# A change to a kernel

A Trainium2 kernel in Tile. Each change is traced through the code before it is run; then its result is given, and at the end why.

## The inputs

From the reference program:

~~~python
kernel_name = 'mk_decoder_preln_d1_seqx_r4_39f440'
~~~

The reference program's inputs, by name, type and shape:

~~~text
x: float32 [16, 128, 256]
ctx_1024: float32 [16, 128, 256]
L0_attn_W_qkv: float32 [256, 768]
L0_attn_W_proj: float32 [256, 256]
L0_attn_b_proj: float32 [256]
L0_attn_lambda_q1: float32 [8]
L0_attn_lambda_k1: float32 [8]
L0_attn_lambda_q2: float32 [8]
L0_attn_lambda_k2: float32 [8]
L0_attn_subln_w: float32 [16]
L0_xattn_Wq: float32 [256, 256]
L0_xattn_bq: float32 [256]
L0_xattn_Wk: float32 [256, 256]
L0_xattn_bk: float32 [256]
L0_xattn_Wv: float32 [256, 256]
L0_xattn_bv: float32 [256]
L0_xattn_Wf: float32 [256, 256]
L0_xattn_bf: float32 [256]
L0_ffn_router_w: float32 [256, 16]
L0_ffn_expert_bias: float32 [16]
L0_ffn_shared_w1: float32 [1, 256, 1024]
L0_ffn_shared_w2: float32 [1, 256, 1024]
L0_ffn_shared_w3: float32 [1, 1024, 256]
L0_ffn_routed_w1: float32 [16, 256, 256]
L0_ffn_routed_w2: float32 [16, 256, 256]
L0_ffn_routed_w3: float32 [16, 256, 256]
~~~

## The kernel

This version passes the check below. Parts that the changes do not touch are left out, as marked.

~~~python
import math
from contextlib import ExitStack
import concourse.bass as bass
import concourse.tile as tile
from concourse import mybir
from concourse.masks import make_identity
from concourse._compat import with_exitstack
F32 = mybir.dt.float32
AF = mybir.ActivationFunctionType
ALU = mybir.AluOpType
AX = mybir.AxisListType
PSUM = bass.MemoryType.PSUM
P = 128
D = 256
NC_ = D // P
B = 16
GB = 4
NG = B // GB
GT = GB * P
H = 16
HD = 8
VD = 2 * HD
NE = 16
RH = 256
NS = 4
NTILE = 2 * B + NE - 1
NSLOT = NTILE * P
NFEW = 2 * B + 4
EPS = 1e-5
LAMBDA_INIT = 0.8 - 0.6 * math.exp(-0.3 * 12)
TEMPERATURE = 8.0
OS = 2.0**-40
SS_LIMIT = 2.0**48
O_CLAMP = 2.0**30
# ... lines 35 to 65 left out
):
    nc = tc.nc
    const = ctx.enter_context(tc.tile_pool(name="const", bufs=1))
    ps = ctx.enter_context(tc.tile_pool(name="banks", bufs=8, space=PSUM))
    sctx = ctx.enter_context(ExitStack())
    share = sctx.enter_context(tc.tile_pool(name="ab_work", bufs=2))
    actx = ctx.enter_context(ExitStack())
    work = actx.enter_context(tc.tile_pool(name="a_work", bufs=2))
    qbs, kbs, k3s, vs = [], [], [], []
    for n in range(2):
        for name, tiles, shape in (
            ("kb", kbs, [P, NC_, 4, GT]), ("qb", qbs, [P, 2 * 4, GT]),
            ("v", vs, [P, GB, H, 32]), ("k3", k3s, [P, 3, GT]),
        ):
            pool = work if n else share
            tiles.append(pool.tile(shape, F32, tag=f"{name}{n}", name=f"{name}{n}", bufs=1))
    aconst = actx.enter_context(tc.tile_pool(name="a_const", bufs=1))
    def cons(shape, name, pool=const):
        return pool.tile(shape, F32, tag=name, name=name)
    def tokens(ap, g):
        return ap[g * GB : (g + 1) * GB].rearrange("b p d -> p b d")
# ... lines 87 to 94 left out
    for g in range(NG):
        xs.append(cons([P, GB, D], f"x{g}"))
    for b in range(GB):
        nc.sync.dma_start(out=xs[0][:, b, :], in_=x[b])
# ... lines 99 to 101 left out
    mhalf = cons([P, 1], "mhalf")
    nc.gpsimd.memset(mhalf, -0.5)
    def statistics(pool, xg, parts=1):
        mv = pool.tile([P, GB, 2], F32, tag="ln_mv", name="ln_mv")
        rs = pool.tile([P, GB], F32, tag="ln_rs", name="ln_rs")
        for b in range(GB):
            st = pool.tile([P, 6], F32, tag="ln_st", name="ln_st", bufs=2)
            nc.vector.bn_stats(st, xg[:, b, :])
            nc.vector.bn_aggr(mv[:, b, :], st)
            if b == GB - 1:
                nc.vector.tensor_scalar(rs, mv[:, :, 1], EPS, None, ALU.add)
                nc.gpsimd.tensor_tensor(rs, rs, mhalf.to_broadcast([P, GB]), ALU.pow)
            if (b + 1) % (GB // parts) == 0:
                yield mv, rs
    def normalize(xg, xn, mv, rs):
        for b in range(GB):
            last = nc.vector.tensor_scalar(
                xn[:, b, :], xg[:, b, :], mv[:, b, 0:1], rs[:, b : b + 1],
                ALU.subtract, ALU.mult,
            )
        return last
    def layernorm(pool, xg, xn):
        return normalize(xg, xn, *next(statistics(pool, xg)))
    def bank(shape, name):
        return ps.tile(shape, F32, tag="ps", name=name)
    def transposed(src, dst, both=False):
        for c in range(NC_):
            pt = bank([P, GB, P], "pt")
            for b in range(GB):
                nc.tensor.transpose(pt[:, b, :], src[:, b, c * P : (c + 1) * P], ident)
            pf = pt.rearrange("p b t -> p (b t)")
            if c == 0 or both:
                nc.scalar.copy(dst[:, c, :], pf)
            else:
                nc.vector.tensor_copy(dst[:, c, :], pf)
    NM = 4 * NC_
    dram = ctx.enter_context(tc.tile_pool(name="slots", bufs=1, space=bass.MemoryType.DRAM))
    xd = dram.tile([NSLOT, D], F32, tag="xd", name="xd")
    yd = dram.tile([NSLOT, D], F32, tag="yd", name="yd")
    pin = tc.keep_in_program_order
    ORDERED = (nc.tensor.engine, nc.vector.engine, nc.scalar.engine, nc.gpsimd.engine)
    def traced():
        return len(nc.cur_bb.bb.instructions)
    def in_order(start, engines):
        last = {}
        for i in nc.cur_bb.bb.instructions[start:]:
            if i.engine in engines:
                if i.engine in last:
                    tc.add_manual_dep(
                        i, last[i.engine].name,
                        mybir.DependencyInfo(
                            mybir.DependencyClass.NoSync, mybir.DependencyReason.DATA
                        ),
                        reason="the order of the text",
                    )
                last[i.engine] = i
    def load(out, in_):
        pin(nc.sync.dma_start(out=out, in_=in_))
    def load_small(out, in_):
        pin(nc.gpsimd.dma_start(out=out, in_=in_))
    def row(ap, n, name, pool=const):
        t = cons([P, n], name, pool)
        load(out=t, in_=ap.partition_broadcast(P))
        return t
    with actx:
# ... lines 167 to 170 left out
        )
        nc.gpsimd.memset(k3s[0], 1.0)
        nc.gpsimd.memset(zeros, 0.0)
        def blank_values(n):
            nc.gpsimd.memset(vs[n], 0.0)
            nc.gpsimd.memset(vs[n][:, :, :, VD : VD + 1], 1.0)
        wqk = aconst.tile([P, NC_, 2, D], F32, tag="wqk", name="wqk")
        def weights_ordered(n):
            for c in range(NC_):
                nc.scalar.copy(
                    wqk[:, c, n, :].rearrange("p (t d j) -> p t d j", d=HD, j=4),
                    wqkv[:, c, n * D : (n + 1) * D].rearrange(
                        "p (t j d) -> p t d j", d=HD, j=4
                    ),
                )
        def normed_tile():
            return share.tile([P, GB, D], F32, tag="xn", name="xn", bufs=1)
        def biased(g):
            pin(nc.gpsimd.tensor_tensor(
                xs[g], xs[g], bproj_r.unsqueeze(1).to_broadcast([P, GB, D]), ALU.add
            ))
        def turns(g, xn):
            xnT = share.tile([P, NC_, GT], F32, tag="xnT", name="xnT", bufs=1)
            transposed(xn, xnT, both=True)
            qT = share.tile([P, NC_, GT], F32, tag="qT", name="qT")
            kT = share.tile([P, NC_, GT], F32, tag="kT", name="kT")
            return xnT, (qT, kT)
        def project(g, xnT, qk, n, e, at=0):
# ... lines 199 to 204 left out
            dst = qk[n]
            nc.scalar.activation(dst[:, e, at:], pp, AF.Copy, scale=1.0 if n else HD**-0.5)
            kb, qb = kbs[g % 2], qbs[g % 2]
            if n and g == 0:
                apart(e, pp, at, GT)
            elif n:
                for j in range(4):
                    nc.sync.dma_start(out=kb[j::4, e, j, :], in_=dst[j::4, e, :])
            else:
                for j in range(4):
                    m = 4 * e + j
                    nc.sync.dma_start(out=qb[m % 3 + 1 :: 4, m, :], in_=dst[j::4, e, :])
        def apart(e, pp, at, to):
            n = to - at
            nc.vector.tensor_tensor(
                kbs[0][:, e, :, at:to], pp.unsqueeze(1).to_broadcast([P, 4, n]),
                own.unsqueeze(2).to_broadcast([P, 4, n]), ALU.mult,
            )
        def keys_by_key(g, kT, e):
            for j in range(4):
                k, r = divmod(4 * e + j, 3)
                nc.sync.dma_start(out=k3s[g % 2][r + 1 :: 4, k, :], in_=kT[j::4, e, :])
# ... lines 227 to 255 left out
        def maxima_rows(b, nm):
            g, i = divmod(b, GB)
            pn = bank([4 * NM, P], "pn")
            nc.tensor.transpose(pn, nm, ident)
            nr = work.tile([4 * NM, P], F32, tag="nr", name="nr")
            nc.scalar.copy(nr, pn)
            for t in range(4):
                nc.sync.dma_start(
                    out=qbs[g % 2][32 * t : 32 * t + 1, :, i * P : (i + 1) * P],
                    in_=nr[NM * t : NM * t + NM, :],
                )
        def probabilities(b, k):
# ... lines 268 to 271 left out
            for t in range(4):
                rows = slice(32 * t, 32 * t + 32)
                pk = bank([P, n, P], "pk")
                nc.tensor.matmul(
                    pk, lhsT=k3s[g % 2][rows, k, i * P : (i + 1) * P],
                    rhs=qbs[g % 2][rows, heads, i * P : (i + 1) * P],
                    start=True, stop=True,
                )
                pr = work.tile([P, 3, P], F32, tag="pr", name="pr", bufs=18)
                nc.scalar.activation(pr[:, 0:n, :], pk, AF.Exp)
                prs.append(pr)
            return prs
        def weigh(b, c, prs):
# ... lines 285 to 295 left out
            ot = work.tile([P, 4, P], F32, tag="ot", name="ot", bufs=2)
            nc.scalar.copy(ot, po)
            return ot
        def averaged(ot, a):
            pt = bank([P, H, 32], "pt")
            by = pt.rearrange("p (t j) d -> p j t d", j=4)
            for j in range(4):
                nc.tensor.transpose(by[:, j], ot[:, j, :], ident)
            rec = work.tile([P, H], F32, tag="rec", name="rec")
            nc.vector.reciprocal(rec, pt[:, :, VD])
            nc.vector.scalar_tensor_tensor(
                a, pt[:, :, 0:VD], OS,
                rec.unsqueeze(2).to_broadcast([P, H, VD]), ALU.mult, ALU.mult,
            )
        def difference(a):
            o = work.tile([P, H, VD], F32, tag="o", name="o")
            nc.vector.scalar_tensor_tensor(o, a[:, 1], neglam, a[:, 0], ALU.mult, ALU.add)
            nc.vector.tensor_scalar(o, o, O_CLAMP, -O_CLAMP, ALU.min, ALU.max)
            sq = work.tile([P, H, VD], F32, tag="sq", name="sq")
            nc.gpsimd.tensor_tensor(sq, o, o, ALU.mult)
            return o, sq
        def scales(o, sq):
            ss = work.tile([P, H], F32, tag="ss", name="ss")
            tc.keep_in_program_order(nc.vector.tensor_reduce(ss, sq, AX.X, ALU.add))
            rms = work.tile([P, H], F32, tag="rms", name="rms")
            nc.vector.tensor_scalar(rms, ss, 1.0 / VD, EPS * OS * OS, ALU.mult, ALU.add)
            nc.gpsimd.tensor_tensor(rms, rms, mhalf.to_broadcast([P, H]), ALU.pow)
            return o, ss, rms
        def normed(o, ss, rms):
            tc.keep_in_program_order(
                nc.vector.scalar_tensor_tensor(rms, ss, SS_LIMIT, rms, ALU.is_lt, ALU.mult)
            )
            nc.gpsimd.tensor_tensor(
                o, o, rms.unsqueeze(2).to_broadcast([P, H, VD]), ALU.mult
            )
            return o
        def output_turned(o):
            of = o.rearrange("p h d -> p (h d)")
            pt = bank([P, NC_, P], "pot")
            for c in range(NC_):
                nc.tensor.transpose(pt[:, c, :], of[:, c * P : (c + 1) * P], ident)
            oT = work.tile([P, NC_, P], F32, tag="oT", name="oT")
            nc.scalar.copy(oT, pt)
            return oT
        def output(b, oT):
            g, i = divmod(b, GB)
            py = bank([P, D], "py")
            for c in range(NC_):
                nc.tensor.matmul(
                    py, lhsT=oT[:, c, :], rhs=wproj[:, c, :],
                    start=(c == 0), stop=(c == NC_ - 1),
                )
            nc.vector.tensor_tensor(xs[g][:, i, :], py, xs[g][:, i, :], ALU.add)
        xn_next = normed_tile()
        xnT = share.tile([P, NC_, GT], F32, tag="xnT", name="xnT", bufs=1)
        first = tuple(
            share.tile([P, NC_, GT], F32, tag=name, name=name) for name in ("qT", "kT")
        )
        def first_normed(bs):
            mv = share.tile([P, GB, 2], F32, tag="ln_mv", name="ln_mv")
            rs = share.tile([P, GB], F32, tag="ln_rs", name="ln_rs")
            for b in bs:
                st = share.tile([P, 6], F32, tag="ln_st", name="ln_st", bufs=2)
# ... lines 359 to 361 left out
            nc.vector.tensor_scalar(rs[:, part], mv[:, part, 1], EPS, None, ALU.add)
            nc.gpsimd.tensor_tensor(
                rs[:, part], rs[:, part], mhalf.to_broadcast([P, len(bs)]), ALU.pow
            )
            yield
            for b in bs:
                last = nc.vector.tensor_scalar(
                    xn_next[:, b, :], xs[0][:, b, :], mv[:, b, 0:1], rs[:, b : b + 1],
                    ALU.subtract, ALU.mult,
                )
            yield last
        others = first_normed([1, 2, 3])
        for _ in first_normed([0]):
            pass
        weights_ordered(1)
        weights_ordered(0)
        idle = bank([P, P], "idle")
        for _ in range(10):
# ... lines 380 to 383 left out
        nc.scalar.copy(xnT[:, :, 0:P], pt)
        next(others)
        for n in (1, 0):
            pp = bank([P, NC_, P], "pp")
            for e in range(NC_):
                for c in range(NC_):
                    nc.tensor.matmul(
                        pp[:, e, :], lhsT=wqk[:, c, n, e * P : (e + 1) * P],
                        rhs=xnT[:, c, 0:P], start=(c == 0), stop=(c == NC_ - 1),
                    )
            if n:
                for e in range(NC_):
                    apart(e, pp[:, e, :], 0, P)
                last_xn = next(others)
                kp = pp
            else:
                nc.scalar.activation(first[0][:, :, 0:P], pp, AF.Copy, scale=HD**-0.5)
        nc.scalar.copy(first[1][:, :, 0:P], kp)
        def first_turns():
            for c in range(NC_):
                pt = bank([P, GB - 1, P], "pt")
                for b in range(1, GB):
                    nc.tensor.transpose(
                        pt[:, b - 1, :], xn_next[:, b, c * P : (c + 1) * P], ident
                    )
                nc.scalar.copy(xnT[:, c, P:].rearrange("p (b t) -> p b t", b=GB - 1), pt)
        fill = nc.gpsimd.memset(qbs[0], 0.0)
        tc.add_manual_dep(
            fill.ins, last_xn.ins.name,
            mybir.DependencyInfo(mybir.DependencyClass.Sync, mybir.DependencyReason.DATA),
            reason="the fills leave the tokens' normalization alone",
        )
        blank_values(0)
        bproj_r = row(b_proj, D, "bproj_r", aconst)
        lam_in = cons([P, 4, HD], "lam_in")
        wproj = cons([P, NC_, D], "wproj", aconst)
        wcol = cons([P, 1], "wcol")
        ones = cons([P, P], "ones")
        nc.gpsimd.memset(ones, 1.0)
        lprod = cons([P, 2, HD], "lprod")
        lsum = cons([P, 2], "lsum")
        lexp = cons([P, 2], "lexp")
        neglam = cons([P, 1], "neglam")
        def lambdas():
            pin(nc.vector.tensor_tensor(lprod, lam_in[:, 0::2, :], lam_in[:, 1::2, :], ALU.mult))
            nc.vector.tensor_reduce(lsum, lprod, AX.X, ALU.add)
            nc.scalar.activation(lexp, lsum, AF.Exp)
            nc.vector.tensor_tensor(neglam, lexp[:, 1:2], lexp[:, 0:1], ALU.subtract)
            nc.vector.tensor_scalar(neglam, neglam, LAMBDA_INIT, None, ALU.subtract)
        def projection():
            pin(nc.vector.tensor_scalar(wcol, wcol, 1.0 - LAMBDA_INIT, None, ALU.mult))
            nc.vector.tensor_scalar(wproj, wproj, wcol, None, ALU.mult)
        def other_half():
            nc.gpsimd.memset(k3s[1], 1.0)
            for c in range(NC_):
                nc.scalar.copy(
                    kbs[1][:, c].rearrange("p j n -> p (j n)"),
                    zeros[:, 0:1].to_broadcast([P, 4 * GT]),
                )
            nc.gpsimd.memset(qbs[1], 0.0)
            blank_values(1)
        lower = cons([P, P], "lower")
        eidx = cons([P, NE], "eidx")
        carry = cons([P, NE, B], "carry")
        tstart = cons([P, NTILE], "tstart")
        def routing_constants():
            nc.gpsimd.memset(lower, 1.0)
            nc.gpsimd.affine_select(
                out=lower, in_=lower, pattern=[[1, P]], compare_op=ALU.is_gt, fill=0.0,
                base=0, channel_multiplier=-1,
            )
            nc.gpsimd.iota(
                eidx, pattern=[[1, NE]], base=-NE, channel_multiplier=0,
                allow_small_or_imprecise_dtypes=True,
            )
            nc.gpsimd.memset(carry, 1.0)
            nc.gpsimd.memset(carry[:, :, 0:1], 0.0)
            nc.gpsimd.iota(
                tstart, pattern=[[P, NTILE]], base=0, channel_multiplier=0,
                allow_small_or_imprecise_dtypes=True,
            )
        ebias_r = cons([P, NE], "ebias_r")
        rw = cons([P, NC_, 32], "rw")
        nc.gpsimd.memset(rw, 0.0)
        def small_loads(b):
            if b == 2:
                for n, ap in enumerate((lq1, lk1, lq2, lk2)):
                    load_small(out=lam_in[:, n, :], in_=ap.partition_broadcast(P))
                for n in range(P // VD):
                    load_small(
                        out=wcol[n * VD : (n + 1) * VD, :],
                        in_=subln_w.rearrange("(p o) -> p o", o=1),
                    )
            elif b == 5:
                load_small(out=ebias_r, in_=expert_bias.partition_broadcast(P))
                load_small(out=rw[:, :, 0:NE], in_=router_w.rearrange("(c p) e -> p c e", p=P))
        later = {k: [] for k in range(1, 9)}
        later[1].append((xs[2], tokens(x, 2)))
        later[2].append((wproj, w_proj.rearrange("(c p) e -> p c e", p=P)))
        later[3].append((xs[3], tokens(x, 3)))
        for k in range(0, NTILE, 4):
            n = min(4, NTILE - k)
            later[4 + k // 12].append((
                xd[k * P : (k + n) * P, :].rearrange("(p r) d -> p (r d)", p=P),
                zeros[:, 0 : n * D],
            ))
        for k in range(NFEW, NTILE, 4):
            n = min(4, NTILE - k)
            later[8].append((
                yd[k * P : (k + n) * P, :].rearrange("(p r) d -> p (r d)", p=P),
                zeros[:, 0 : n * D],
            ))
        class cross:
            pass
        def part(shape):
            n = math.prod(shape[1:])
            t = cross.rest[:, cross.taken : cross.taken + n]
            cross.taken += n
            if len(shape) == 3:
                t = t.rearrange("p (a b) -> p a b", a=shape[1])
            return t
        def s_tile(shape, tag, name):
            return share.tile(shape, F32, tag=tag, name=name, bufs=1)
        def cross_contexts():
            ctx_all = s_tile([P, B, D], "kb0", "ctx")
            cross.ctxs = [ctx_all[:, g * GB : (g + 1) * GB, :] for g in range(NG)]
            for g in range(NG):
                load(out=cross.ctxs[g], in_=tokens(ctx_in, g))
        def cross_rest():
            cross.pr = s_tile([P, 3, GB, P], "k30", "x_pr")
            cross.rest, cross.taken = s_tile([P, 16 * D], "qb0", "x_rest"), 0
            cross.cT, cross.mixT = part([P, NC_, GT]), part([P, NC_, GT])
            cross.wv, cross.wvf = part([P, NC_, D]), part([P, NC_, D])
            cross.bvb, cross.bf = part([P, NC_, P]), part([P, D])
            cross.bq, cross.bk, cross.bv = part([P, NC_]), part([P, NC_]), part([P, NC_])
        def cross_weights():
            xw_all = s_tile([P, 4, NC_, D], "v0", "xw")
            cross.xw = {name: xw_all[:, n] for n, name in enumerate("qkvf")}
            def load_w(name, ap):
                load(out=cross.xw[name], in_=ap.rearrange("(c p) e -> p c e", p=P))
            load_w("q", wqT)
            load_w("k", wkT)
            with nc.allow_non_contiguous_dma(reason="small bias vectors, a value a partition"):
                for t, ap in ((cross.bq, bq), (cross.bk, bk), (cross.bv, bv)):
                    load(out=t, in_=ap.rearrange("(c p) -> p c", p=P))
# ... lines 529 to 531 left out
        def value_weights_turned():
# ... lines 533 to 540 left out
            for m in range(NC_):
                nc.vector.tensor_scalar(
                    cross.bvb[:, m, :], ones, cross.bv[:, m : m + 1], None, ALU.mult
                )
        def value_weights():
# ... lines 546 to 553 left out
            nc.vector.tensor_copy(wvf, pw)
            pb = bank([P, D], "pvb")
            for m in range(NC_):
                nc.tensor.matmul(
                    pb, lhsT=cross.bvb[:, m, :], rhs=xw["f"][:, m, :],
                    start=(m == 0), stop=(m == NC_ - 1),
                )
            nc.vector.tensor_tensor(cross.bf, pb, cross.bf, ALU.add)
        soft = {}
        class ln:
            pass
        def cross_stats(g):
            ln.x = next(statistics(share, xs[g]))
        def cross_normed(g):
            cross.xn = normed_tile()
            normalize(xs[g], cross.xn, *ln.x)
        def turned(g):
            xg, cg = xs[g], cross.ctxs[g]
            cross.xnT = share.tile([P, NC_, GT], F32, tag="xnT", name="xnT", bufs=1)
            transposed(cg, cross.cT)
            transposed(cross.xn, cross.xnT)
            nc.gpsimd.tensor_tensor(xg, xg, cg, ALU.add)
        def projected(w, from_t):
            dst = share.tile([P, NC_, GT], F32, tag=f"{w}T", name=f"{w}T")
            for e in range(NC_):
# ... lines 579 to 584 left out
                if w == "q":
                    nc.vector.tensor_scalar(
                        dst[:, e, :], pp, cross.bq[:, e : e + 1], 1.0 / TEMPERATURE,
                        ALU.add, ALU.mult,
                    )
                else:
                    nc.scalar.activation(
                        dst[:, e, :], pp, AF.Identity, bias=cross.bk[:, e : e + 1]
                    )
            return dst
        def scored(g, qT, kT):
# ... lines 596 to 603 left out
            nmax = share.tile([P, GB], F32, tag="nmax", name="nmax")
            nc.vector.tensor_reduce(nmax, psc, AX.X, ALU.max, negate=True)
            pr = cross.pr[:, g % 2]
            den = share.tile([P, GB], F32, tag="den", name="den")
# ... lines 608 to 612 left out
            rec = share.tile([P, GB], F32, tag="xrec", name="rec")
            nc.vector.reciprocal(rec, den)
            return pr, rec
        def by_key(pr):
            ppt = bank([P, GB, P], "ppt")
            for b in range(GB):
                nc.tensor.transpose(ppt[:, b, :], pr[:, b, :], ident)
            prT = cross.pr[:, 2]
            nc.vector.tensor_copy(prT, ppt)
            return prT
        def mixed(g, prT):
            for e in range(NC_):
                pc = bank([P, GB, P], "pc")
                for b in range(GB):
                    nc.tensor.matmul(
                        pc[:, b, :], lhsT=cross.ctxs[g][:, b, e * P : (e + 1) * P],
                        rhs=prT[:, b, :], start=True, stop=True,
                    )
                nc.scalar.copy(cross.mixT[:, e, :], pc.rearrange("p b t -> p (b t)"))
        def finished(g, rec):
            pre = cross.ctxs[g]
            for b2 in range(GB // 2):
# ... lines 635 to 642 left out
                for i in range(2):
                    b = 2 * b2 + i
                    nc.vector.scalar_tensor_tensor(
                        pre[:, b, :], pf[:, i, :], rec[:, b : b + 1], cross.bf,
                        ALU.mult, ALU.add,
                    )
        def gelu(g):
            pre = cross.ctxs[g]
            nc.scalar.activation(pre, pre, AF.Gelu)
            adds = nc.gpsimd if g < NG - 1 else nc.vector
            adds.tensor_tensor(xs[g], xs[g], pre, ALU.add)
        def queries(g):
            cross.qT = projected("q", cross.xnT)
        def keys(g):
            cross.kT = projected("k", cross.cT)
        def softmax(g):
            soft[g] = scored(g, cross.qT, cross.kT)
        def probs_by_key(g):
            cross.prT = by_key(soft[g][0])
        def mixes(g):
            mixed(g, cross.prT)
        def finishes(g):
            finished(g, soft.pop(g)[1])
        qk = {0: first}
        nms, prs, ots, as_, diffs, os_, oTs, xnTs, lns = {}, {}, {}, {}, {}, {}, {}, {}, {}
        def max0(b):
            nms[b] = work.tile([P, 4 * NM], F32, tag="nm", name="nm")
            maxima(b, 0, qk[b // GB][0], nms[b])
        def max1(b):
            maxima(b, 1, qk[b // GB][0], nms[b])
        def rows(b):
            maxima_rows(b, nms.pop(b))
            for to, of in later.pop(b + 1, ()):
                load(out=to, in_=of)
        def pk0(b):
            prs[b] = [probabilities(b, 0)]
        def pk1(b):
            prs[b].append(probabilities(b, 1))
        def pk2(b):
            prs[b].append(probabilities(b, 2))
        def po0(b):
            ots[b] = weigh(b, 0, prs[b])
        def avg0(b):
            as_[b] = work.tile([P, 2, H, VD], F32, tag="a", name="a")
            averaged(ots[b], as_[b][:, 0])
        def po1(b):
            ots[b] = weigh(b, 1, prs.pop(b))
        def avg1(b):
            averaged(ots.pop(b), as_[b][:, 1])
            diffs[b] = difference(as_.pop(b))
        def scale(b):
            diffs[b] = scales(*diffs[b])
        def norm(b):
            os_[b] = normed(*diffs.pop(b))
        def turn(b):
            oTs[b] = output_turned(os_.pop(b))
        def put(b):
            output(b, oTs.pop(b))
        def stat0(g):
            lns[g] = statistics(share, xs[g], 2)
            next(lns[g])
        def stat1(g):
            lns[g] = next(lns[g])
        def tokens_normed(g):
            xnTs[g] = normed_tile()
            normalize(xs[g], xnTs[g], *lns.pop(g))
            biased(g)
        def tokens_turned(g):
            xnTs[g], qk[g] = turns(g, xnTs[g])
        def key0(g):
            project(g, xnTs[g], qk[g], 1, 0)
            keys_by_key(g, qk[g][1], 0)
        def key1(g):
            project(g, xnTs[g], qk[g], 1, 1)
            keys_by_key(g, qk[g][1], 1)
        def query0(g):
            project(g, xnTs[g], qk[g], 0, 0)
        def query1(g):
            project(g, xnTs[g], qk[g], 0, 1)
        def val0(g):
            values(g, xnTs[g], 0)
        def val1(g):
            values(g, xnTs[g], 1)
        def head(b):
            small_loads(b)
            if b == 1:
                project(0, xnT, first, 1, 1, P)
                project(0, xnT, first, 0, 1, P)
                for e in range(NC_):
                    keys_by_key(0, first[1], e)
            elif b == B - 3:
                cross_contexts()
            elif b == B - 2:
                cross_rest()
            elif b == B - 1:
                cross_weights()
        def side(b):
            if b == 0:
                project(0, xnT, first, 1, 0, P)
                project(0, xnT, first, 0, 0, P)
            elif b == 1:
                values(0, xnT, 0)
                values(0, xnT, 1)
            elif b == 2:
                biased(0)
            elif b == 4:
                routing_constants()
        def last(b):
            if b == 2:
                lambdas()
            elif b == 3:
                projection()
        def step(k):
            g, i = divmod(k, GB)
            n = g + 1 if g + 1 < NG else -1
            return (
                (head, k), (rows, k - 1), (turn, k - 5), (max0, k), (first_batches, k),
                (avg0, k - 3), (po1, k - 3), (pk0, k - 2), (scale, k - 4),
                (query1, n if i == 3 else -1), (key1, n if i == 2 else -1), (put, k - 5),
                (tokens_normed, n if i == 1 else -1), (stat0, n if i == 0 else -1), (pk1, k - 2),
                (max1, k), (norm, k - 4), (query0, n if i == 2 else -1),
                (val1, g if g and i == 0 else -1), (avg1, k - 3), (stat1, n if i == 0 else -1),
                (side, k), (val0, n if i == 3 else -1), (tokens_turned, n if i == 1 else -1),
                (key0, n if i == 1 else -1), (pk2, k - 2), (last, k), (po0, k - 2),
            )
        def first_batches(b):
            if b == 0:
                other_half()
                first_turns()
        ending = """
            scale:8 max0:12 rows:11 avg0:9 turn:7 head:12 po1:9 put:7 pk0:10 avg1:9 pk1:10
            max1:12 norm:8 cross_stats:0 val1:3 po0:10 pk2:10 max0:13 rows:12 turn:8 avg0:10
            head:13 po1:10 pk0:11 scale:9 put:8 pk1:11 max1:13 po0:11 norm:9 pk2:11 avg1:10
            max0:14 rows:13 avg0:11 head:14 turn:9 cross_normed:0 po1:11 pk0:12 scale:10 pk1:12
            max1:14 po0:12 norm:10 pk2:12 put:9 max0:15 rows:14 head:15 turn:10 avg1:11 avg0:12
            po1:12 pk0:13 put:10 turned:0 pk1:13 scale:11 max1:15 norm:11 cross_stats:1 po0:13
            pk2:13 queries:0 cross_normed:1 rows:15 avg1:12 avg0:13 po1:13 turn:11 pk0:14 put:11
            pk1:14 value_weights_turned scale:12 avg1:13 norm:12 keys:0 po0:14 pk2:14
            value_weights avg0:14 turned:1 po1:14 pk0:15 scale:13 pk1:15 turn:12 softmax:0 po0:15
            cross_stats:2 avg1:14 put:12 norm:13 probs_by_key:0 pk2:15 queries:1 avg0:15
            cross_normed:2 po1:15 turn:13 scale:14 norm:14 mixes:0 put:13 keys:1 finishes:0
            avg1:15 turn:14 softmax:1 turned:2 scale:15 probs_by_key:1 put:14 norm:15 gelu:0
            queries:2 mixes:1 turn:15 put:15 cross_stats:3 cross_normed:3 keys:2
        """
        pieces = {f.__name__: f for f in (
            max0, max1, rows, pk0, pk1, pk2, po0, avg0, po1, avg1, scale, norm, turn, put, head, side,
            key1, query0, query1, val0, val1,
            cross_stats, cross_normed, turned, queries, value_weights_turned, value_weights, keys,
            softmax, probs_by_key, mixes, finishes, gelu,
        )}
        for k in range(12):
            for do, n in step(k):
                if n >= 0:
                    do(n)
        for piece in ending.split():
            name, _, n = piece.partition(":")
            pieces[name](*([int(n)] if n else []))
        assert not (nms or prs or ots or diffs or os_ or oTs)
    wpool = ctx.enter_context(tc.tile_pool(name="ffn_w", bufs=1, side="right"))
    cpool = ctx.enter_context(tc.tile_pool(name="c_keep", bufs=1, side="right"))
    hpool = ctx.enter_context(tc.tile_pool(name="c_work", bufs=1, side="right"))
    rctx = ctx.enter_context(ExitStack())
    rpool = rctx.enter_context(tc.tile_pool(name="c_route", bufs=1, side="right"))
    units = []
    for u in range(NS):
        ws = []
        for n, sw in enumerate((sw1, sw2, sw3)):
            t = wpool.tile([P, NC_, D], F32, tag=f"w{n}_{u}", name=f"w{n}_{u}")
            if n < 2:
                w_src = sw[0][:, u * RH : (u + 1) * RH]
            else:
                w_src = sw[0][u * RH : (u + 1) * RH, :]
            load(out=t, in_=w_src.rearrange("(c p) f -> p c f", p=P))
            ws.append(t)
        units.append(ws)
    xT = [
        cpool.tile([P, NC_, GT], F32, tag=f"xT{g}", name=f"xT{g}") for g in range(NG)
    ]
    xns = [
        rpool.tile([P, GB, D], F32, tag=f"xn{g}", name=f"xn{g}") for g in range(NG)
    ]
    sc = rpool.tile([P, B, NE], F32, tag="sc", name="sc")
    def experts_stats(g):
        ln.r = next(statistics(rpool, xs[g]))
    def experts_normed(g):
        normalize(xs[g], xns[g], *ln.r)
    def routed_turned(g):
        transposed(xns[g], xT[g], both=True)
    def routed_to(g):
        pl = bank([P, P], "pl")
        for c in range(NC_):
            for b in range(GB):
                nc.tensor.matmul(
                    pl[32 * b : 32 * b + 32, :], lhsT=rw[:, c, :],
                    rhs=xT[g][:, c, b * P : (b + 1) * P],
                    start=(c == 0), stop=(c == NC_ - 1),
                )
        ln.l = rpool.tile([P, P], F32, tag="lT", name="lT", bufs=2)
        nc.scalar.copy(ln.l, pl)
    def logits(g):
        pt = bank([P, GB, 32], "plt")
        nc.tensor.transpose(pt.rearrange("p b e -> p (b e)"), ln.l, ident)
        nc.vector.tensor_copy(sc[:, g * GB : (g + 1) * GB, :], pt[:, :, 0:NE])
    def shared_half(g, u, f, h):
        w1, w2, _ = units[u]
        fs = slice(f * P, (f + 1) * P)
        pa, pb = bank([P, GT], "pa"), bank([P, GT], "pb")
        for w, pp in ((w1, pa), (w2, pb)):
            for c in range(NC_):
                nc.tensor.matmul(
                    pp, lhsT=w[:, c, fs], rhs=xT[g][:, c, :],
                    start=(c == 0), stop=(c == NC_ - 1),
                )
        yield
        act = hpool.tile([P, GT], F32, tag="act", name="act", bufs=2)
        nc.scalar.activation(act, pa, AF.Silu)
        nc.vector.tensor_tensor(h[:, f, :], act, pb, ALU.mult)
    def shared_down(g, hs, bs):
        py = bank([P, len(bs), D], "py")
        for i, b in enumerate(bs):
            for u in range(NS):
                for f in range(NC_):
                    nc.tensor.matmul(
                        py[:, i, :], lhsT=hs[u][:, f, b * P : (b + 1) * P],
                        rhs=units[u][2][:, f, :],
                        start=(u == 0 and f == 0), stop=(u == NS - 1 and f == NC_ - 1),
                    )
        rows = slice(bs[0], bs[-1] + 1)
        nc.vector.tensor_tensor(xs[g][:, rows, :], py, xs[g][:, rows, :], ALU.add)
    BRANCH = (2, 0, 1)
    def shared_parts():
        for g in range(NG):
            hs = []
            for u in range(NS):
                hs.append(hpool.tile([P, NC_, GT], F32, tag="h", name="h", bufs=NS))
                for f in range(NC_):
                    half = shared_half(g, u, f, hs[u])
                    next(half)
                    if (g, u, f) == BRANCH:
                        yield
                    for _ in half:
                        pass
                    yield
            for bs in ((0, 1), (2, 3)) if g < NG - 1 else ((0, 1), (2,), (3,)):
                shared_down(g, hs, bs)
                yield
    shared = shared_parts()
    with sctx:
        going = """
            softmax:2 turned:3 probs_by_key:2 finishes:1 experts_stats:0 mixes:2 queries:3 gelu:1
            experts_normed:0 experts_stats:1 finishes:2 experts_normed:1 routed_turned:0 keys:3
            routed_to:0 softmax:3 logits:0 gelu:2 half probs_by_key:3 routed_turned:1 half
            mixes:3 routed_to:1 experts_stats:2 finishes:3 experts_normed:2 gelu:3
            experts_stats:3 half routed_turned:2 logits:1 half routed_to:2 experts_normed:3 half
            logits:2 routed_turned:3 half routed_to:3 half logits:3 half
        """
        pieces = {f.__name__: f for f in (
            cross_stats, cross_normed, turned, queries, keys, softmax, probs_by_key, mixes, finishes,
            gelu, experts_stats, experts_normed, routed_turned, routed_to, logits,
        )}
        pieces["half"] = lambda: next(shared)
        for piece in going.split():
            name, _, n = piece.partition(":")
            pieces[name](*([int(n)] if n else []))
    rwpool = ctx.enter_context(tc.tile_pool(name="routed_w", bufs=1))
    w3 = rwpool.tile([P, NE * NC_, D], F32, tag="w3", name="w3")
    for e in range(NE):
        ec = slice(e * NC_, (e + 1) * NC_)
        load(out=w3[:, ec, :], in_=rw3[e].rearrange("(c p) f -> p c f", p=P))
    nc.scalar.activation(sc, sc, AF.Sigmoid)
    def r_tile(shape, name, dtype=F32, pool=rpool):
        return pool.tile(shape, dtype, tag=name, name=name)
    V = nc.vector
    full = [P, B, NE]
    sel = r_tile(full, "sel")
    V.tensor_tensor(sel, sc, ebias_r.unsqueeze(1).to_broadcast(full), ALU.add)
    def first_max(s, n):
        top = r_tile([P, B], f"top{n}")
        V.tensor_reduce(top, s, AX.X, ALU.max)
        eq = r_tile(full, "eq")
        V.tensor_tensor(eq, s, top.unsqueeze(2).to_broadcast(full), ALU.is_equal)
        V.tensor_tensor(eq, eq, eidx.unsqueeze(1).to_broadcast(full), ALU.mult)
        at = r_tile([P, B], f"at{n}")
        V.tensor_reduce(at, eq, AX.X, ALU.min)
        hot = r_tile(full, f"hot{n}")
        V.tensor_tensor(
            hot, eidx.unsqueeze(1).to_broadcast(full), at.unsqueeze(2).to_broadcast(full),
            ALU.is_equal,
        )
        return hot
    hot1 = first_max(sel, 1)
    V.scalar_tensor_tensor(sel, hot1, -3.0e38, sel, ALU.mult, ALU.add)
    hot2 = first_max(sel, 2)
    chosen = r_tile(full, "chosen")
    V.tensor_tensor(chosen, hot1, hot2, ALU.add)
    for _ in range(3):
        next(shared)
    pw = ps.tile([P, 2, B * NE], F32, tag="ps", name="pw")
# ... lines 941 to 946 left out
    V.tensor_tensor_scan(
        upto.rearrange("p e t -> p (e t)"), carry.rearrange("p e t -> p (e t)"),
        tot.rearrange("p e t -> p (e t)"), 0.0, ALU.mult, ALU.add,
    )
    ni = r_tile([P, NE], "ni", mybir.dt.int32)
    V.tensor_scalar(ni, upto[:, :, B - 1], float(P - 1), None, ALU.add)
    V.tensor_scalar(ni, ni, 7, 7, ALU.arith_shift_right, ALU.arith_shift_left)
    npad = r_tile([P, NE], "npad")
    V.tensor_copy(npad, ni)
    end = r_tile([P, NE], "end")
    V.tensor_tensor_scan(end, ones[:, 0:NE], npad, 0.0, ALU.mult, ALU.add)
    base = r_tile([P, NE], "base")
    V.tensor_tensor(base, end, npad, ALU.subtract)
# ... lines 960 to 962 left out
    slot = r_tile(full, "slot")
# ... lines 964 to 967 left out
    slots, gates = [], []
    for n, hot in enumerate((hot1, hot2)):
        prod = r_tile(full, "eq")
        V.tensor_tensor(prod, hot, slot, ALU.mult)
        s = r_tile([P, B], f"s{n}")
        V.tensor_reduce(s, prod, AX.X, ALU.add)
        si = r_tile([P, B], f"si{n}", mybir.dt.int32, cpool)
        V.tensor_copy(si, s)
        slots.append(si)
    past = r_tile([P, NTILE, NE], "past")
    V.tensor_tensor(
# ... lines 979 to 982 left out
    V.tensor_reduce(eid, past, AX.X, ALU.add)
    eidi = r_tile([P, NTILE], "eidi", mybir.dt.int32, cpool)
    V.tensor_scalar(eidi, eid, float(NE - 1), None, ALU.min)
    for n, hot in enumerate((hot1, hot2)):
        prod = r_tile(full, "eq")
        V.tensor_tensor(prod, hot, sc, ALU.mult)
        gate = r_tile([P, B], f"gate{n}", F32, cpool)
        V.tensor_reduce(gate, prod, AX.X, ALU.add)
        gates.append(gate)
    lasti = r_tile([P, 1], "lasti", mybir.dt.int32, cpool)
    V.tensor_copy(lasti, end[:, NE - 1 : NE])
    prior = []
    for t in range(B):
        for n in range(2):
            i = nc.gpsimd.indirect_dma_start(
                out=xd[:, :],
                out_offset=bass.IndirectOffsetOnAxis(ap=slots[n][:, t : t + 1], axis=0),
# ... lines 1000 to 1002 left out
            if prior:
                tc.declare_no_dep(
                    i.ins, group="dispatch", reason="every pair has a slot of its own"
                )
            tc.add_to_no_dep_group("dispatch", i.ins)
            prior.append(i)
    rctx.close()
    wk2 = ctx.enter_context(tc.tile_pool(name="c_rows", bufs=1, side="right"))
    fetched = {}
    def tile_in(j):
        xr = wk2.tile([P, D], F32, tag="xr", name="xr", bufs=4)
        rows = nc.sync.dma_start(out=xr, in_=xd[j * P : (j + 1) * P, :])
        at = traced()
        e = nc.sync.value_load(eidi[0:1, j : j + 1], min_val=0, max_val=NE - 1)
        behind = fetched.get(j - 3, rows if j < 3 else None)
        if behind is not None:
            for i in nc.cur_bb.bb.instructions[at:]:
                tc.add_manual_dep(
                    i, behind.ins.name,
                    mybir.DependencyInfo(
                        mybir.DependencyClass.NoSync, mybir.DependencyReason.DATA
                    ),
                    reason="the numbers are not needed at once",
                )
        w12 = rwpool.tile([P, NC_, 2, RH], F32, tag="w12", name="w12", bufs=6)
# ... lines 1028 to 1032 left out
        pt = ps.tile([P, NC_, P], F32, tag="ps", name="pxt")
        for c in range(NC_):
            nc.tensor.transpose(pt[:, c, :], xr[:, c * P : (c + 1) * P], ident)
        xrT = wk2.tile([P, NC_, P], F32, tag="xrT", name="xrT", bufs=3)
        V.tensor_copy(xrT, pt)
        return xrT, w12
    def tile_up(j, xrT, w12):
        pu = ps.tile([P, 2, NC_, P], F32, tag="ps", name="pu")
# ... lines 1041 to 1047 left out
        act = wk2.tile([P, NC_, P], F32, tag="ract", name="ract", bufs=2)
        nc.scalar.activation(act, pu[:, 0], AF.Silu)
        hT = wk2.tile([P, NC_, P], F32, tag="hT", name="hT", bufs=3)
        V.tensor_tensor(hT, act, pu[:, 1], ALU.mult)
        return hT
    def tile_down(j, hT, e):
        py = ps.tile([P, D], F32, tag="ps", name="pyr")
        for f in range(NC_):
            nc.tensor.matmul(
                py, lhsT=hT[:, f, :], rhs=w3[:, bass.ds(e * NC_ + f, 1), :],
                start=(f == 0), stop=(f == NC_ - 1),
            )
        yr = wk2.tile([P, D], F32, tag="yr", name="yr", bufs=3)
        nc.scalar.copy(yr, py)
        nc.sync.dma_start(out=yd[j * P : (j + 1) * P, :], in_=yr)
    def combine():
        for t in range(B):
            g, i = divmod(t, GB)
            for n in range(2):
                yg = wk2.tile([P, D], F32, tag="yg", name="yg", bufs=8)
                nc.gpsimd.indirect_dma_start(
                    out=yg,
                    out_offset=None,
                    in_=yd[:, :],
                    in_offset=bass.IndirectOffsetOnAxis(ap=slots[n][:, t : t + 1], axis=0),
                )
                V.scalar_tensor_tensor(
                    xs[g][:, i, :], yg, gates[n][:, t : t + 1], xs[g][:, i, :],
                    ALU.mult, ALU.add,
                )
                yield
    NLATE = 3
    for _ in range(7 + 2 + 5 - NLATE - 1):
        next(shared)
    used = nc.values_load(lasti[0:1, 0:1], min_val=2 * B * P, max_val=NSLOT)
    next(shared)
    def routed_tiles(first, last, late=0, fill=()):
        for _ in range(late):
            next(shared)
        fetched.clear()
        a, u = {}, {}
        for k in range(first, last + 4):
            if k < last:
                a[k] = tile_in(k)
            if k == first and fill:
                next(shared)
                next(shared)
            if k - 2 in a:
                u[k - 2] = tile_up(k - 2, *a.pop(k - 2))
            if k - 3 in u:
                e = nc.tensor.value_load(
                    eidi[0:1, k - 3 : k - 2], min_val=0, max_val=NE - 1
                )
                tile_down(k - 3, u.pop(k - 3), e)
            if k in fill:
                next(shared)
        assert not (a or u)
    in_order(begin, ORDERED)
    with tc.If(used > NFEW * P):
        begin = traced()
        routed_tiles(NFEW, NTILE)
        in_order(begin, ORDERED)
    begin = traced()
    routed_tiles(0, NFEW, 1 + NLATE, (NFEW + 1, NFEW + 2))
    gathered = combine()
    for k in range(1 + 11):
        next(shared)
        for _ in range((0, 3, 3, 3, 3, 3, 3, 3, 3, 8, 0, 0)[k]):
            next(gathered)
        if k in (3, 6, 8):
            g = (3, 6, 8).index(k)
            nc.sync.dma_start(out=tokens(out, g), in_=xs[g])
        elif k >= 9:
            bs = (slice(0, 2), slice(2, 3), slice(3, 4))[k - 9]
            nc.sync.dma_start(out=tokens(out, 3)[:, bs, :], in_=xs[3][:, bs, :])
    in_order(begin, ORDERED)
_INS = [
    "x",
    "ctx_1024",
    "L0_attn_W_qkv",
    "L0_attn_W_proj",
    "L0_attn_b_proj",
    "L0_attn_lambda_q1",
    "L0_attn_lambda_k1",
    "L0_attn_lambda_q2",
    "L0_attn_lambda_k2",
    "L0_attn_subln_w",
    "L0_xattn_Wq",
    "L0_xattn_bq",
    "L0_xattn_Wk",
    "L0_xattn_bk",
    "L0_xattn_Wv",
    "L0_xattn_bv",
    "L0_xattn_Wf",
    "L0_xattn_bf",
    "L0_ffn_router_w",
    "L0_ffn_expert_bias",
    "L0_ffn_shared_w1",
    "L0_ffn_shared_w2",
    "L0_ffn_shared_w3",
    "L0_ffn_routed_w1",
    "L0_ffn_routed_w2",
    "L0_ffn_routed_w3",
]
_TRANSPOSED = {"L0_xattn_Wq", "L0_xattn_Wk", "L0_xattn_Wv", "L0_xattn_Wf"}
_OUT = ((16, 128, 256), "float32")
def kernel(**inputs):
    import numpy as _np
    import concourse.bacc as _bacc
    from concourse.bass_utils import run_bass_kernel_spmd as _run
    nc = _bacc.Bacc("TRN2", target_bir_lowering=False, num_devices=1)
    arrays, args = {}, []
    for name in _INS:
        a = _np.asarray(inputs[name])
        a = _np.ascontiguousarray(a.T if name in _TRANSPOSED else a)
        arrays[f"in_{name}_dram"] = a
        args.append(
            nc.dram_tensor(
                f"in_{name}_dram", a.shape, mybir.dt.from_np(a.dtype), kind="ExternalInput"
            ).ap()
        )
    shape, dtype = _OUT
    args.append(
        nc.dram_tensor(
            "out_0_dram", shape, mybir.dt.from_np(_np.dtype(dtype)), kind="ExternalOutput"
        ).ap()
    )
# ... lines 1175 to 1179 left out
~~~

## The check

Each version is built for the chip and then run in the instruction-level simulator with its race detector on. The run must end, and the outputs must be finite and agree with the reference within bounds. A version can fail by a data race, a semaphore race, a deadlock, NaN or inf, wrong values, a read of memory that it has not written, or a refusal by the build. The simulator fills memory that was never written with NaN and refuses most reads of bytes that still belong to an earlier tile. Tile gives a tile its slot at its first write; tiles of one tag take their slots in the order in which the code first writes them, while other ready work may be reordered; a deadlock over slots is found when the kernel is built.

## Change 1, to the kernel above

~~~diff
--- before.py
+++ after.py
@@ -849,14 +849,25 @@
         pa, pb = bank([P, GT], "pa"), bank([P, GT], "pb")
         for w, pp in ((w1, pa), (w2, pb)):
             for c in range(NC_):
-                nc.tensor.matmul(
+                ln.product = nc.tensor.matmul(
                     pp, lhsT=w[:, c, fs], rhs=xT[g][:, c, :],
                     start=(c == 0), stop=(c == NC_ - 1),
                 )
         yield
         act = hpool.tile([P, GT], F32, tag="act", name="act", bufs=2)
-        nc.scalar.activation(act, pa, AF.Silu)
-        nc.vector.tensor_tensor(h[:, f, :], act, pb, ALU.mult)
+        ends = (
+            nc.scalar.activation(act, pa, AF.Silu),
+            nc.vector.tensor_tensor(h[:, f, :], act, pb, ALU.mult),
+        )
+        if (g, u, f) == BRANCH:
+            for i in ends:
+                tc.add_manual_dep(
+                    i.ins, ln.product.ins.name,
+                    mybir.DependencyInfo(
+                        mybir.DependencyClass.Sync, mybir.DependencyReason.DATA
+                    ),
+                    reason="the parted half ends behind the branch",
+                )
     def shared_down(g, hs, bs):
         py = bank([P, len(bs), D], "py")
         for i, b in enumerate(bs):
@@ -870,6 +881,7 @@
         rows = slice(bs[0], bs[-1] + 1)
         nc.vector.tensor_tensor(xs[g][:, rows, :], py, xs[g][:, rows, :], ALU.add)
     BRANCH = (2, 0, 1)
+    parted = []
     def shared_parts():
         for g in range(NG):
             hs = []
@@ -879,9 +891,12 @@
                     half = shared_half(g, u, f, hs[u])
                     next(half)
                     if (g, u, f) == BRANCH:
-                        yield
-                    for _ in half:
-                        pass
+                        parted.append(half)
+                    else:
+                        for i in (*parted, half):
+                            for _ in i:
+                                pass
+                        parted.clear()
                     yield
             for bs in ((0, 1), (2, 3)) if g < NG - 1 else ((0, 1), (2,), (3,)):
                 shared_down(g, hs, bs)
@@ -1108,7 +1123,7 @@
         routed_tiles(NFEW, NTILE)
         in_order(begin, ORDERED)
     begin = traced()
-    routed_tiles(0, NFEW, 1 + NLATE, (NFEW + 1, NFEW + 2))
+    routed_tiles(0, NFEW, NLATE, (NFEW + 1, NFEW + 2))
     gathered = combine()
     for k in range(1 + 11):
         next(shared)
~~~

### Trace

**Step 1. The hunks.**
- `shared_half`: each matmul result is stored as `ln.product`. The Silu and the multiply are collected in `ends`. For (g, u, f) == BRANCH = (2, 0, 1), both get a manual Sync dependency on `ln.product`. This touches banks `pa`, `pb`, tag `act` (2 slots) and `h[:, f, :]`.
- `parted = []`: a new Python list.
- `shared_parts`: the extra `yield` at BRANCH is gone. The half is stored in `parted`, and its ending is issued by the next half. This touches the generator count, PSUM lifetimes, and the order of `act` and `h` writes.
- The `routed_tiles(0, NFEW, ...)` call: `late` goes from 1 + NLATE = 4 to NLATE = 3.

**Step 2. Does the generator still yield as often as it is resumed?**
Yields before: 4 × 8 halves = 32, one extra at BRANCH, and downs 2 + 2 + 2 + 3 = 9, in all 42. After: 41.
Resumes: `going` holds `half` 2 + 3 + 3 = 8 times. The loop over `range(3)` gives 11, and `range(7 + 2 + 5 - NLATE - 1)` = 10 gives 21. The one after `values_load` gives 22. The call inside the If has `late=0` and an empty `fill`, so it adds none. In the second call `late` was 4 and is now 3, giving 25. `k == first and fill` adds 2, giving 27. `fill` holds 37 and 38, both inside range(0, 40), giving 29. The last loop adds 12, giving 41.
41 resumes meet 41 yields, so no StopIteration arises. The old sum is 42 against 42, so the left-out lines need hold no further resume.

**Step 3. Which resume holds BRANCH?**
g = 0 and g = 1 take 10 each. Resume 21 is (2,0,0) and resume 22 is (2,0,1). Resume 22 stands directly before the first `in_order` and the If, as before. Its four matmuls are issued there, `parted` holds the generator, and `yield` returns. No ending is issued before the If, as in the old text.
Resume 23 is now (2,1,0), in the block after the If. `next(half)` issues its four matmuls. Then `for i in (*parted, half)` issues the old Silu and multiply first and its own second. `parted.clear()` follows, so resume 24, (2,1,1), finds an empty list and runs only its own ending.
For every g, u, f except BRANCH the list is empty or flushed, so no generator is lost.

**Step 4. What does `ln.product` name when the dependencies are made?**
The parted generator resumes after the matmuls of (2,1,0). `ln.product` is then the last of those, w2 with c = 1, in the current block. It is not a matmul from before the If. `ln` is the class defined earlier in the same function; its other fields in printed code are `x`, `r` and `l`, so `product` overwrites none. The name is set before its first read.
The form `(i.ins, name, DependencyInfo(Sync, DATA))` is the form used by `fill` on `last_xn.ins.name`.

**Step 5. Can the new dependencies close a cycle?**
The Silu (ScalarE) waits for a TensorE matmul placed earlier in the text. That matmul reads `w[:, c, fs]` of `units[1]` and `xT[2]`, and writes a new bank. It reads nothing that the parted Silu or multiply writes. `in_order(begin, ORDERED)` links each engine's instructions in text order: TensorE (2,1,0) matmuls; ScalarE parted Silu, then the new Silu; VectorE parted multiply, then the new multiply. All edges point backward in text, so the data and order edges form no cycle.

**Step 6. Can the cycle arise over PSUM slots?**
The parted `pa`, `pb` hold 2 of 8 banks through the If, as before. After it, `pa`, `pb` of (2,1,0) are written before the parted pair is freed: 4 banks live. Each routed body inside the If ends with `assert not (a or u)` and all its tiles read, so those banks can be freed without the parted ending. The halves before BRANCH have their endings issued already. Four or more banks can be free for two requests. The slot question closes.

**Step 7. The `act` and `h` tags.**
`act` has 2 slots. Its tile is made after the `yield`, so first writes go (2,0,0), (2,0,1), (2,1,0), in text order. Each is read by the multiply right behind it.
`h` has NS = 4 slots. The g = 2, u = 0 tile is first written by (2,0,0). `hs[1]` is created before the parted multiply but first written after it. It needs the slot of g = 1's second tile, whose readers are `shared_down(1, ...)`, already issued in resumes 19 and 20. The parted multiply writes `h[:, 1, :]` of `hs[0]`. Its first reader is `shared_down(2, ...)`, many resumes later. No unwritten read appears.

**Step 8. Is the parted read of `pa`, `pb` still ordered behind its own matmuls?**
The Silu still reads `pa`, written by the pre-If matmuls, and the multiply still reads `pb`, so the tracked dependencies remain. The manual one adds a wait on a later TensorE matmul. The Trainium skill's TensorE page states that MATMULs start and complete in program order, so that wait covers the earlier writes too.
A bank conflict between the Silu on the old `pa` and the (2,1,0) matmuls would need a shared bank; two live tiles have separate ones. The multiply reads `act` from SBUF and one tensor from PSUM, within the one-PSUM-input limit on the PSUM page.
The added wait raises a threshold on the same producer engine, so no second incrementer of that wait enters.

**Step 9. Do the later resumes still align with outputs?**
Old resumes 31 to 42 become 30 to 41 with the same pieces. k = 0 is `shared_down(2, (2,3))`, k = 1 to 8 are the g = 3 halves, and k = 9, 10, 11 are the three downs. Gathers reach 9 at k = 3 (8 needed), 18 at k = 6 (16 needed), 24 at k = 8 (24 needed) and 32 at k = 9. The output DMAs come after every add into their rows.
After the `late` resumes of the second `routed_tiles`, both versions have issued up to (2,2,0), so PSUM and `h` use from there on matches.

**Step 10. Values.**
The products, the Silu, and the accumulation flags are the same. `start` and `stop` are untouched, and each group of the half has its own bank, so there no `first_mm` clears another group's bits. `tile_in` and `tile_up` are partly left out; the diff does not touch them.

**Step 11. Forecast.**
No fault was found. The riskiest access is the parted Silu and multiply reading banks filled before the If, after two more banks are taken. It is closed by the retained tile dependencies, by `ln.product` lying earlier in the same block, and by 4 live banks of 8. The generator count closes at 41. What remains is how the builder treats the extra Sync edge next to a dependency that crosses the If. The version is expected to pass.

Verdict before the run: it passes the check (chance of passing: 88 in 100).

### Result

The version deadlocked.

~~~text
DeadlockException: Deadlock detected!
Tile pxt_4272 (needed by I-4257, BassTileConditionalBlock from kernel.py::1121) is waiting for a slot of tag 'ps' of pool 'banks' (bufs=8); only 2 of that tag's slots are held (by pa_4251, pb_4252), but this control-flow block can't start until as many are free as its body uses.
If the tiles on a line above must be live at the same time, raise bufs= for their tag or give some of them another tag.
  line 1190, in kernel: with tile.TileContext(nc) as tc:
~~~

## Trying a fix

The conditional block I-4257, from `with tc.If(used > NFEW * P):`, cannot start: tag `ps` has 8 slots, `pa_4251` and `pb_4252` hold 2, and only 6 are free. They are the banks of BRANCH, filled by resume 22. Their release needs the parted Silu and multiply. Without the added edge these could be scheduled before the If. `ln.product` names the last matmul of (2,1,0), whose banks are first written after the body's `ps` tiles, such as `pxt_4272`. So body waits for release, release for endings, endings for that matmul, matmul for body. The change's `tc.add_manual_dep` set this off. A repair must let the endings precede the If; `bufs` cannot grow beyond the 8 banks. Removing the edge keeps the deferred tracing and shorter resume count.

~~~diff
--- before.py
+++ after.py
@@ -850,5 +850,5 @@
         for w, pp in ((w1, pa), (w2, pb)):
             for c in range(NC_):
-                ln.product = nc.tensor.matmul(
+                nc.tensor.matmul(
                     pp, lhsT=w[:, c, fs], rhs=xT[g][:, c, :],
                     start=(c == 0), stop=(c == NC_ - 1),
@@ -856,17 +856,6 @@
         yield
         act = hpool.tile([P, GT], F32, tag="act", name="act", bufs=2)
-        ends = (
-            nc.scalar.activation(act, pa, AF.Silu),
-            nc.vector.tensor_tensor(h[:, f, :], act, pb, ALU.mult),
-        )
-        if (g, u, f) == BRANCH:
-            for i in ends:
-                tc.add_manual_dep(
-                    i.ins, ln.product.ins.name,
-                    mybir.DependencyInfo(
-                        mybir.DependencyClass.Sync, mybir.DependencyReason.DATA
-                    ),
-                    reason="the parted half ends behind the branch",
-                )
+        nc.scalar.activation(act, pa, AF.Silu)
+        nc.vector.tensor_tensor(h[:, f, :], act, pb, ALU.mult)
     def shared_down(g, hs, bs):
         py = bank([P, len(bs), D], "py")
~~~

The parted Silu and multiply depend again on their own operands only, and each is the first of its engine in the block behind the If, so `in_order` gives them no predecessor there. They can run early and release both banks. The 41 yields still meet 41 resumes, and the ScalarE and VectorE orders equal those of the passing kernel. The remaining risk is that tracing them after the next half's matmuls changes the scheduler's choice; that seems small. Chance of passing: 93 in 100.

The patched version passed the check.

The run confirms that the Sync edge set the deadlock off, since nothing else of substance was removed; it was in the simulator, not on a chip. The patch cures the fault and keeps the deferred tracing and the shorter count. It gives up the order that held the endings behind the branch. "A repair must let the endings precede the If" is too strong: the message also offers another tag, with fewer `ps` slots.

## Why change 1 failed

The deciding rule is in the message: a control-flow block starts only when as many slots of a tag are free as its body uses. Tile schedules an `If` as one unit, and the check states that first writes of one tag keep the order of the code. The message shows that this body needs more than the 6 slots left free. Where a block needs a slot that is held at its entry, nothing that frees the slot may wait for work that must itself follow the block, such as a later first write of that tag. Before the change no edge tied the endings to anything behind the block: they had no manual dependency, and as the first of their engines after `begin = traced()` they got no predecessor from `in_order(begin, ORDERED)`.

On a chip. The build stops while the instructions are being ordered, so no program exists and nothing reaches a chip.

The trace in hindsight. Step 6 went wrong: "The parted `pa`, `pb` hold 2 of 8 banks through the If, as before." It took text order for schedule order and counted 4 live banks after the block, never the demand at its entry. The block's demand is the same in the patched version, which passes, so there the pair is freed before the block starts.

Step 5 looked only at data and order edges and left out the slot edges at the block. The stated write order, the If as one scheduling unit, `bufs=8`, and 33 `ps` allocations in the body (11 tiles with `pxt`, `pu` and `pyr` each) made this a suspicion to follow before the run.

Step 8 is right that the wait on a later matmul covers the earlier writes, but it did not ask how long that wait keeps the banks held. Step 11 gave "4 live banks of 8" among its reasons, though it named the added edge and the If as what remained open. The generator count, 41 resumes for 41 yields, recounts correctly and holds in the patched version too.

To carry over. When a manual edge makes the reader of a live tile wait for an instruction traced behind an If, add the slot edges to the graph: the block's demand for free slots at entry, and the code order of first writes within the tag. A reader traced behind the block may previously have been free to run before it.
